# Second-layer attention: moving the softmax division from the Vector engine to GpSimd, with a double-buffered sum

A Trainium2 kernel in raw Bass, reviewed for correctness before it was run.

## The reference

~~~python
import numpy as np
import jax
import jax.numpy as jnp
def _softmax(x, axis=-1):
    return jax.nn.softmax(x, axis=axis)
def _gelu(x):
    return jax.nn.gelu(x, approximate=True)
def _silu(x):
    return jax.nn.silu(x)
def _sigmoid(x):
    return jax.nn.sigmoid(x)
def _layernorm(x, axis=-1, eps=1e-05):
    m = jnp.mean(x, axis=axis, keepdims=True)
    v = jnp.var(x, axis=axis, keepdims=True)
    return (x - m) / jnp.sqrt(v + eps)
def _scatter_add(tgt, idx, src, axis=0):
    return tgt.at[idx].add(src)
def _segment_sum(src, seg, n):
    return jax.ops.segment_sum(src, seg, n)
kernel_name = 'mk_seq_postln_d2_jaxref_r8_0aea3e'
def setup_inputs(seed: int=0):
    np.random.seed(seed)
    _w = jnp.asarray
    def _L0_attn_setup():
        import jax, jax.numpy as jnp
        import numpy as np
        N_HEADS = 16
        SCALE = 8.0
        key = jax.random.key(seed)
        k1, k2, k3, k4 = jax.random.split(key, 4)
        b, n, d_model, inner = (8, 256, 128, 128)
        x = jax.random.normal(k1, (b, n, d_model), dtype=jnp.float32)
        Wqkv = jax.random.normal(k2, (3 * inner, d_model), dtype=jnp.float32) * (1.0 / np.sqrt(d_model))
        Wproj = jax.random.normal(k3, (d_model, inner), dtype=jnp.float32) * (1.0 / np.sqrt(inner))
        bproj = jax.random.normal(k4, (d_model,), dtype=jnp.float32) * 0.01
        return {'x': x, 'Wqkv': Wqkv, 'Wproj': Wproj, 'bproj': bproj}
    _L0_attn_in = _L0_attn_setup()
    def _L0_ffn_setup():
        import jax, jax.numpy as jnp
        import numpy as np
        B, S, D, O, E, K = (4, 256, 128, 128, 8, 2)
        key = jax.random.key(seed)
        ks = jax.random.split(key, 5)
        scale_in = 1.0 / np.sqrt(D)
        x = jax.random.normal(ks[0], (B, S, D), dtype=jnp.float32)
        gate_w = jax.random.uniform(ks[1], (E, D), jnp.float32, -scale_in, scale_in)
        gate_b = jax.random.uniform(ks[2], (E,), jnp.float32, -scale_in, scale_in)
        expert_w = jax.random.uniform(ks[3], (E, D, O), jnp.float32, -scale_in, scale_in)
        expert_b = jax.random.uniform(ks[4], (E, O), jnp.float32, -scale_in, scale_in)
        return {'x': x, 'gate_w': gate_w, 'gate_b': gate_b, 'expert_w': expert_w, 'expert_b': expert_b}
    _L0_ffn_in = _L0_ffn_setup()
    def _L1_attn_setup():
        import jax, jax.numpy as jnp
        import numpy as np
        D = 128
        H = 16
        DH = D // H
        B, N = (4, 128)
        key = jax.random.key(seed)
        k0, k1, k2 = jax.random.split(key, 3)
        x = jax.random.normal(k0, (B, N, D), jnp.float32)
        Wkqv = jax.random.normal(k1, (H, D, 2 * D + DH), jnp.float32) * 0.02
        bkqv = jnp.zeros((H, 2 * D + DH), jnp.float32)
        Wp = jax.random.normal(k2, (D, D), jnp.float32) * 0.02
        bp = jnp.zeros((D,), jnp.float32)
        return {'x': x, 'Wkqv': Wkqv, 'bkqv': bkqv, 'Wp': Wp, 'bp': bp}
    _L1_attn_in = _L1_attn_setup()
    def _L1_ffn_setup():
        import jax, jax.numpy as jnp
        import numpy as np
        E = 8
        K = 2
        D = 128
        H = 342
        B, S = (2, 256)
        def _moe_forward(x, centroid, Wg, bg, W1, b1, W2, b2):
            T = x.shape[0] * x.shape[1]
            xs = x.reshape(T, D)
            d2 = jnp.sum(xs * xs, axis=-1, keepdims=True) + jnp.sum(centroid * centroid, axis=-1)[None, :] - 2.0 * (xs @ centroid.T)
            dist = jnp.sqrt(jnp.maximum(d2, 1e-12))
            w, sel = jax.lax.top_k(dist, K)
            w = jax.nn.softmax(w.astype(jnp.float32), axis=1).astype(x.dtype)
            we = jnp.zeros((T, E), dtype=x.dtype).at[jnp.arange(T)[:, None], sel].add(w)
            out = jnp.zeros_like(xs)
            for e in range(E):
                h = jax.nn.silu(xs @ Wg[e] + bg[e]) * (xs @ W1[e] + b1[e])
                out = out + we[:, e:e + 1] * (h @ W2[e] + b2[e])
            return out.reshape(x.shape)
        key = jax.random.key(seed)
        ks = jax.random.split(key, 9)
        scale = 0.02
        return {'x': jax.random.normal(ks[0], (B, S, D), dtype=jnp.float32), 'centroid': jax.random.normal(ks[1], (E, D), dtype=jnp.float32), 'Wg': jax.random.normal(ks[2], (E, D, H), dtype=jnp.float32) * scale, 'bg': jnp.zeros((E, H), dtype=jnp.float32), 'W1': jax.random.normal(ks[3], (E, D, H), dtype=jnp.float32) * scale, 'b1': jnp.zeros((E, H), dtype=jnp.float32), 'W2': jax.random.normal(ks[4], (E, H, D), dtype=jnp.float32) * scale, 'b2': jnp.zeros((E, D), dtype=jnp.float32)}
    _L1_ffn_in = _L1_ffn_setup()
    _d = {'L0_attn_x': _L0_attn_in['x'], 'L0_attn_Wqkv': _L0_attn_in['Wqkv'], 'L0_attn_Wproj': _L0_attn_in['Wproj'], 'L0_attn_bproj': _L0_attn_in['bproj'], 'L0_ffn_gate_w': _L0_ffn_in['gate_w'], 'L0_ffn_gate_b': _L0_ffn_in['gate_b'], 'L0_ffn_expert_w': _L0_ffn_in['expert_w'], 'L0_ffn_expert_b': _L0_ffn_in['expert_b'], 'L1_attn_Wkqv': _L1_attn_in['Wkqv'], 'L1_attn_bkqv': _L1_attn_in['bkqv'], 'L1_attn_Wp': _L1_attn_in['Wp'], 'L1_attn_bp': _L1_attn_in['bp'], 'L1_ffn_centroid': _L1_ffn_in['centroid'], 'L1_ffn_Wg': _L1_ffn_in['Wg'], 'L1_ffn_bg': _L1_ffn_in['bg'], 'L1_ffn_W1': _L1_ffn_in['W1'], 'L1_ffn_b1': _L1_ffn_in['b1'], 'L1_ffn_W2': _L1_ffn_in['W2'], 'L1_ffn_b2': _L1_ffn_in['b2']}
    _x0 = _d['L0_attn_x']
    _d['L0_attn_x'] = jax.random.normal(jax.random.fold_in(jax.random.key(seed), 1), (16, 512, 128), dtype=_x0.dtype)
    del _x0
    return _d
def reference(L0_attn_x, L0_attn_Wqkv, L0_attn_Wproj, L0_attn_bproj, L0_ffn_gate_w, L0_ffn_gate_b, L0_ffn_expert_w, L0_ffn_expert_b, L1_attn_Wkqv, L1_attn_bkqv, L1_attn_Wp, L1_attn_bp, L1_ffn_centroid, L1_ffn_Wg, L1_ffn_bg, L1_ffn_W1, L1_ffn_b1, L1_ffn_W2, L1_ffn_b2):
    def _L0_attn_ref(x, Wqkv, Wproj, bproj):
        import jax, jax.numpy as jnp
        import numpy as np
        N_HEADS = 16
        SCALE = 8.0
        b, n, _ = x.shape
        qkv = jnp.einsum('bnm,fm->bnf', x, Wqkv)
        qkv = qkv.reshape(b, n, N_HEADS, -1)
        dh = qkv.shape[3] // 3
        q, k, v = (qkv[..., :dh], qkv[..., dh:2 * dh], qkv[..., 2 * dh:])
        scores = jnp.einsum('bnhd,bngd->bnhg', q, k) / SCALE
        attn = jax.nn.softmax(scores, axis=-1)
        out = jnp.einsum('bnhg,bngd->bnhd', attn, v)
        out = out.reshape(b, n, -1)
        return jnp.einsum('bni,mi->bnm', out, Wproj) + bproj
    def _L0_ffn_ref(x, gate_w, gate_b, expert_w, expert_b):
        import jax, jax.numpy as jnp
        import numpy as np
        B, S, D, O, E, K = (4, 256, 128, 128, 8, 2)
        logits = jnp.einsum('bsd,ed->bse', x, gate_w) + gate_b
        if K < E:
            topv, topi = jax.lax.top_k(logits, K)
            keep = jax.nn.one_hot(topi, E, dtype=jnp.float32).sum(axis=-2)
            logits = jnp.where(keep > 0, logits, -jnp.inf)
        gate_score = jax.nn.softmax(logits, axis=-1)
        expert_out = jnp.einsum('bsd,edo->bseo', x, expert_w) + expert_b
        out = jnp.einsum('bseo,bse->bso', expert_out, gate_score)
        return out
    def _L1_attn_ref(x, Wkqv, bkqv, Wp, bp):
        import jax, jax.numpy as jnp
        import numpy as np
        D = 128
        H = 16
        DH = D // H
        B, N = (4, 128)
        Bm, Nm, Dm = x.shape
        y = jnp.einsum('bnd,hde->bhne', x, Wkqv) + bkqv[None, :, None, :]
        k = y[..., :Dm]
        q = y[..., Dm:2 * Dm]
        v = y[..., 2 * Dm:]
        A = jnp.einsum('bhnd,bhmd->bhnm', q, k) / jnp.sqrt(jnp.float32(Dm))
        mask = jnp.tril(jnp.ones((Nm, Nm), dtype=bool))
        A = jnp.where(mask[None, None], A, -jnp.inf)
        A = jax.nn.softmax(A, axis=-1)
        sa = jnp.einsum('bhnm,bhmd->bnhd', A, v).reshape(Bm, Nm, Dm)
        return sa @ Wp + bp
    def _L1_ffn_ref(x, centroid, Wg, bg, W1, b1, W2, b2):
        import jax, jax.numpy as jnp
        import numpy as np
        E = 8
        K = 2
        D = 128
        H = 342
        B, S = (2, 256)
        def _moe_forward(x, centroid, Wg, bg, W1, b1, W2, b2):
            T = x.shape[0] * x.shape[1]
            xs = x.reshape(T, D)
            d2 = jnp.sum(xs * xs, axis=-1, keepdims=True) + jnp.sum(centroid * centroid, axis=-1)[None, :] - 2.0 * (xs @ centroid.T)
            dist = jnp.sqrt(jnp.maximum(d2, 1e-12))
            w, sel = jax.lax.top_k(dist, K)
            w = jax.nn.softmax(w.astype(jnp.float32), axis=1).astype(x.dtype)
            we = jnp.zeros((T, E), dtype=x.dtype).at[jnp.arange(T)[:, None], sel].add(w)
            out = jnp.zeros_like(xs)
            for e in range(E):
                h = jax.nn.silu(xs @ Wg[e] + bg[e]) * (xs @ W1[e] + b1[e])
                out = out + we[:, e:e + 1] * (h @ W2[e] + b2[e])
            return out.reshape(x.shape)
        return _moe_forward(x, centroid, Wg, bg, W1, b1, W2, b2)
    x = L0_attn_x
    x = _layernorm(x + _L0_attn_ref(x, L0_attn_Wqkv, L0_attn_Wproj, L0_attn_bproj), axis=-1)
    x = _layernorm(x + _L0_ffn_ref(x, L0_ffn_gate_w, L0_ffn_gate_b, L0_ffn_expert_w, L0_ffn_expert_b), axis=-1)
    x = _layernorm(x + _L1_attn_ref(x, L1_attn_Wkqv, L1_attn_bkqv, L1_attn_Wp, L1_attn_bp), axis=-1)
    x = _layernorm(x + _L1_ffn_ref(x, L1_ffn_centroid, L1_ffn_Wg, L1_ffn_bg, L1_ffn_W1, L1_ffn_b1, L1_ffn_W2, L1_ffn_b2), axis=-1)
    return x
_drawn_inputs = setup_inputs
def setup_inputs(seed=0):
    import zlib
    import numpy as np
    out = dict(_drawn_inputs(seed))
    spreads = {'L1_attn_bkqv': (0.0, 0.372),
     'L1_attn_bp': (0.0, 0.1),
     'L1_ffn_bg': (0.0, 0.8),
     'L1_ffn_b1': (0.0, 0.8),
     'L1_ffn_b2': (0.0, 0.447)}
    factors = {'L1_attn_Wkqv': 8.0,
     'L1_attn_Wp': 2.737,
     'L1_ffn_Wg': 7.464,
     'L1_ffn_W1': 7.396,
     'L1_ffn_W2': 6.721}
    for name, (base, spread) in spreads.items():
        noise = np.random.default_rng([zlib.crc32(name.encode()), seed]).standard_normal(out[name].shape)
        drawn = base * np.exp(spread * noise) if base else spread * noise
        out[name] = jnp.asarray(drawn.astype(out[name].dtype))
    for name, factor in factors.items():
        out[name] = (out[name] * factor).astype(out[name].dtype)
    return out
~~~

## The kernel before

This version passed the check below.

Parts that the change does not touch are left out, as marked.

~~~python
from contextlib import ExitStack
import concourse.bass as bass
from concourse import mybir
ALU = mybir.AluOpType
ACT = mybir.ActivationFunctionType
F32 = mybir.dt.float32
BF16 = mybir.dt.bfloat16
F16 = mybir.dt.float16
U32 = mybir.dt.uint32
I32 = mybir.dt.int32
AX_X = mybir.AxisListType.X
P = 128
H = 16
DH = P // H
E = 8
EPS = 1e-5
MASKED = -1e30
def when(eng, semaphore, count):
    if not isinstance(count, int) or count > 0:
        eng.wait_ge(semaphore, count)
def wait_alone(eng, semaphore, count, passed):
    eng.wait_ge(semaphore, count)
# ... lines 23 to 34 left out
def layer0(nc, sh, xT_in, wqkv, wproj, bproj, gate_w, gate_b, expert_w, expert_b, wv1, keep):
    x_all, xT_all, v_all, ident, ones = keep
    NP = sh.tiles // 2
    HH = H * H
    sems = []
    with ExitStack() as ctx:
        def sb(name, shape, dt=F32):
            return ctx.enter_context(nc.sbuf_tensor(name, shape, dt))
        def pb(name):
            return ctx.enter_context(nc.psum_tensor(name, [P, 4 * P], F32))
        def sem(name):
            sems.append(nc.alloc_semaphore(name))
# ... lines 47 to 122 left out
        NWEIGHTS = 8
        GATE_STEPS = 8
# ... lines 125 to 140 left out
        with nc.Block() as block:
# ... lines 142 to 178 left out
            def _(pool):
# ... lines 180 to 190 left out
                def by_head(t):
                    return t[:, :].rearrange("p (h g) -> p h g", g=H)
                def normalise(u, j):
                    s = 2 * u + j
                    pool.wait_ge(recips_ready, s + 1)
                    when(pool, pv_multiplied, 2 * s)
                    pool.tensor_tensor(by_head(probs), by_head(exps),
                                       exp_rec[:, :].unsqueeze(2).to_broadcast([P, 2 * H, H]),
                                       ALU.mult).then_inc(probs_ready, 1)
                def pv_products(u, j, a):
                    s = 2 * u + j
                    pool.wait_ge(probs_ready, s + 1)
                    when(pool, pv_summed, 2 * (s - 1) + a + 1)
                    pool.tensor_tensor(
# ... lines 205 to 207 left out
                        kv[j][:, (2 * a + 1) * P:(2 * a + 2) * P].rearrange("p (g d) -> p g d", d=DH)
                        .unsqueeze(2).to_broadcast([P, H, H, DH]), ALU.mult).then_inc(pv_multiplied, 1)
                def pairs(t):
                    return t[:, :].rearrange("p (a c) -> p a c", c=2)
                def inverse1(u, j):
# ... lines 213 to 219 left out
                    pool.wait_ge(var1_ready, 2 * s + 1)
                    pool.tensor_tensor(rstd1[:, :], var1[:, :], minus_half[:, :], ALU.pow).then_inc(rstd1_made, 1)
                    pool.wait_ge(rstd1_made, s + 1)
                    pool.wait_ge(var1_ready, 2 * (s + 1))
                    pool.tensor_tensor(shift1[:, :], mean1[:, :], rstd1[:, :], ALU.mult).then_inc(shift1_ready, 1)
                def inverse2(u, j):
                    s = 2 * u + j
# ... lines 227 to 232 left out
                    pool.wait_ge(var2_ready, 2 * s + 1)
                    pool.tensor_tensor(rstd2[:, :], var2[:, :], minus_half[:, :], ALU.pow).then_inc(rstd2_made, 1)
                    pool.wait_ge(rstd2_made, s + 1)
                    pool.wait_ge(var2_ready, 2 * (s + 1))
                    pool.tensor_tensor(shift2[:, :], mean2[:, :], rstd2[:, :], ALU.mult).then_inc(shift2_ready, 1)
                def step(u, j, part):
                    if part[2]:
# ... lines 240 to 372 left out
            def _(act):
# ... lines 374 to 409 left out
                def apply_gates(u, j, a, half):
# ... lines 411 to 414 left out
                    for e in range(4 * half, 4 * half + 4):
                        last = act.activation(tile(gated[a], e), tile(ps_y[half], e % 4), ACT.Copy,
                                              scale=gates[:, a * E + e:a * E + e + 1])
                    last.then_inc(gated_ready, 1)
                def copy_gT(u, j):
                    s = 2 * u + j
# ... lines 421 to 483 left out
            def _(dve):
# ... lines 485 to 487 left out
                def moments_1(u, j):
# ... lines 489 to 495 left out
                    for a in range(2):
                        wait_alone(dve, stats1_made, 2 * s + a + 1, passed)
                        dve.bn_aggr(tile(mv1, a, 2), tile(stats1, a, 6)).then_inc(moments1, 1)
                def moments_2(u, j):
# ... lines 500 to 506 left out
                    for a in range(2):
                        wait_alone(dve, stats2_made, 2 * s + a + 1, passed)
                        dve.bn_aggr(tile(mv2, a, 2), tile(stats2, a, 6)).then_inc(moments2, 1)
                def qk_products(u, j, a):
# ... lines 511 to 513 left out
                    dve.tensor_tensor(
                        tile(qk_prod, a, HH * DH).rearrange("p (h g d) -> p h g d", h=H, g=H),
                        ps_qkv[a][:, 0:P].rearrange("p (h d) -> p h d", h=H).unsqueeze(2)
                        .to_broadcast([P, H, H, DH]),
                        kv[j][:, 2 * a * P:(2 * a + 1) * P].rearrange("p (g d) -> p g d", g=H)
                        .unsqueeze(1).to_broadcast([P, H, H, DH]), ALU.mult).then_inc(qk_multiplied, 1)
                def gate(u, j):
                    s = 2 * u + j
                    base = GATE_STEPS * s
                    dve.wait_ge(logits_ps, s + 1)
                    when(dve, gates_ready, s)
                    dve.sem_inc(passed, 1)
                    for a in range(2):
                        dve.max(tile(top, a, 8), tile(ps_logits, a, E)).then_inc(tops_found, 1)
                    wait_alone(dve, tops_found, 2 * (s + 1), passed)
                    for a in range(2):
                        dve.max_index(tile(top_idx, a, 8), tile(top, a, 8), tile(ps_logits, a, E))\
# ... lines 531 to 538 left out
                    dve.tensor_tensor(picked[:, :].rearrange("p (a e r) -> p a e r", a=2, r=2),
                                      iota[:, :].rearrange("p (a e r) -> p a e r", a=2, r=2),
                                      index.unsqueeze(2).to_broadcast(by_rank), ALU.is_equal).then_inc(gate_step, 1)
                    dve.wait_ge(gate_step, base + 4)
                    weights = ps_gw.rearrange("p (a r) -> p a r", r=2)
                    dve.reciprocal(weights[:, :, 0], ps_gden).then_inc(gate_step, 1)
                    dve.wait_ge(gate_step, base + 6)
                    dve.tensor_tensor(weights[:, :, 1], gexp[:, :], weights[:, :, 0], ALU.mult).then_inc(gate_step, 1)
                    dve.wait_ge(gate_step, base + 7)
                    dve.tensor_tensor(weighted[:, :].rearrange("p (a e r) -> p a e r", a=2, r=2),
                                      picked[:, :].rearrange("p (a e r) -> p a e r", a=2, r=2),
                                      weights.unsqueeze(2).to_broadcast(by_rank), ALU.mult).then_inc(gate_step, 1)
                    dve.wait_ge(gate_step, base + 8)
                    when(dve, gT_ps, s)
                    when(dve, gated_ready, 4 * s)
                    dve.sem_inc(passed, 1)
                    dve.tensor_reduce(gates[:, :].rearrange("p (a e) -> p a e", a=2),
                                      weighted[:, :].rearrange("p (a e r) -> p a e r", a=2, r=2), AX_X, ALU.add)\
                       .then_inc(gates_ready, 1)
                def qk_sums(u, j):
                    s = 2 * u + j
                    dve.wait_ge(qk_multiplied, 2 * (s + 1))
                    when(dve, scores_shifted, 2 * s)
                    dve.tensor_reduce(ps_scores[:, :], by_head(qk_prod[:, :], DH), AX_X, ALU.add)\
                       .then_inc(scores_summed, 1)
                def find_max(u, j):
# ... lines 565 to 567 left out
                def shift_scores(u, j):
# ... lines 569 to 571 left out
                    for a in range(2):
                        dve.tensor_tensor(by_head(tile(shifted, a, HH)), by_head(tile(ps_scores, a, HH)),
                                          tile(score_max, a, H).unsqueeze(2).to_broadcast([P, H, H]),
                                          ALU.subtract).then_inc(scores_shifted, 1)
                def exp_sums(u, j):
                    s = 2 * u + j
                    when(dve, recips_ready, s)
                    for a in range(2):
                        dve.wait_ge(exps_ready, 2 * s + a + 1)
                        dve.tensor_reduce(tile(exp_sum, a, H), by_head(tile(exps, a, HH)), AX_X, ALU.add)\
                           .then_inc(exps_summed, 1)
                def exp_recips(u, j):
                    s = 2 * u + j
                    dve.wait_ge(exps_summed, 2 * (s + 1))
                    when(dve, probs_ready, s)
                    dve.reciprocal(exp_rec[:, :], exp_sum[:, :]).then_inc(recips_ready, 1)
                def step(u, j, part):
                    if part[3]:
# ... lines 590 to 600 left out
                        shift_scores(u, j)
                        exp_sums(u, j)
                        exp_recips(u, j)
                steps(dve, step)
    nc.clear_and_free_semaphores(sems)
    nc.all_engine_barrier()
def attention1(nc, sh, wqT, wkT, bq, keep, sa_all):
    xT_all, v_all, ident = keep
    S, B = sh.seq, sh.blocks
    NK = sh.batches * H
    PV = DH + 1
    PARTS = 3
    RAISE = 2.0 ** 15
    SCALE = float(P) ** -0.5
    with ExitStack() as ctx:
        def sb(name, shape, dt=F32):
            return ctx.enter_context(nc.sbuf_tensor(name, shape, dt))
        def sem(name):
            return ctx.enter_context(nc.semaphore(name))
        wq = sb("wq_sb", [P, H * P])
        wk = sb("wk_sb", [P, H * P])
        bq_sb = sb("bq_sb", [P, H])
        m_all = sb("m_all", [P, H * P])
        mb_all = sb("mb_all", [P, H])
        m_head = [sb(f"m_head{j}", [P, P]) for j in range(2)]
        mask = sb("mask", [P, S])
        qm = [sb(f"qm{j}", [P, S]) for j in range(2)]
        neg_max = sb("neg_max", [P, B])
        probs = [sb(f"p{i}", [P, (i + 1) * P]) for i in range(B)]
        groups = ((3,), (2, 0), (1,))
        width = [sum(i + 1 for i in group) * P for group in groups]
        group_of = {3: (0, 0), 2: (1, 0), 0: (1, 3 * P), 1: (2, 0)}
        leadT = [sb(f"leadT{g}", [P, n], F16) for g, n in enumerate(width)]
        restT = [sb(f"restT{g}", [P, n], F16) for g, n in enumerate(width)]
        v_parts = [sb(f"v_parts{j}", [P, B * PARTS * PV], BF16) for j in range(2)]
        v_rest = sb("v_rest", [P, B * PV])
        out_sum, recip = sb("out_sum", [P, B * PV]), sb("recip", [P, B])
        ps_low, ps_s2, ps_s3, ps_t0, ps_t1 = (
            ctx.enter_context(nc.psum_tensor(name, [P, S], F32)) for name in ("ps_low", "ps_s2", "ps_s3", "ps_t0", "ps_t1"))
        ps_s = (ps_low[:, 2 * P:3 * P], ps_low[:, 0:2 * P], ps_s2[:, 0:3 * P], ps_s3[:, :])
        ps_t = (ps_t0, ps_t1, ps_t0)
        ps_m = (ps_low, ps_s2, ps_s3, ps_t0)
        ps_qm = ctx.enter_context(nc.psum_tensor("ps_qm", [P, S], F32))
        ps_o = ctx.enter_context(nc.psum_tensor("ps_o", [P, S], F32))
        out_ps = ps_o[:, 0:B * PARTS * PV].rearrange("p (i n) -> p i n", n=PARTS * PV)
        weights_in = sem("b_weights_in")
        consts_zeroed, consts_made = sem("b_consts_zeroed"), sem("b_consts_made")
        m_ps, m_sb = sem("m_ps"), sem("m_sb")
        mb_ps, mb_sb = sem("mb_ps"), sem("mb_sb")
        m_head_ready = sem("m_head_ready")
        qm_ps, qm_sb = sem("qm_ps"), sem("qm_sb")
        scores_ps = {i: sem(f"scores_ps{i}") for i in (1, 2, 3)}
        max_ready = [sem(f"max_ready{i}") for i in range(B)]
        probs_ready = [sem(f"probs_ready{i}") for i in range(B)]
        pT_ps = [sem(f"pT_ps{g}") for g in range(3)]
        lead_ready = [sem(f"lead_ready{g}") for g in range(3)]
        rest_ready = [sem(f"rest_ready{g}") for g in range(3)]
        v_rest_step, v_parts_ready, out_summed = sem("v_rest_step"), sem("v_parts_ready"), sem("out_summed")
        passed, passed_dve = sem("b_passed"), sem("b_passed_dve")
        out_ready_ps = sem("out_ready_ps")
        recips_ready, out_ready = sem("b_recips_ready"), sem("out_ready")
        def steps(step):
            def one(k):
                step(k // 2, k % 2, k + 1 < NK, k >= 1, k < NK)
            def run(eng):
                for k in range(4):
                    one(k)
                with eng.Fori(1, NK // 4 - 1) as v:
                    for j in range(4):
                        step(2 * v + j // 2, j % 2, True, True, True)
                for k in range(NK - 4, NK + 1):
                    one(k)
            return run
        def before(u, j, k):
            return u + (j - k) // 2, (j - k) % 2
        sa_steps = sa_all[:, :].rearrange("p (k i c) -> p k i c", i=B, c=DH)
        def sequence(u):
            return u // (H // 2)
        with nc.Block() as block:
            @block.sync
            def _(sp):
                sp.dma_start(wq[:, :], wqT).then_inc(weights_in, 16)
                sp.dma_start(wk[:, :], wkT).then_inc(weights_in, 16)
                sp.dma_start(bq_sb[:, :], bq).then_inc(weights_in, 16)
            @block.gpsimd
            def _(pool):
                pool.memset(mask[:, :], 0.0).then_inc(consts_zeroed, 1)
                pool.wait_ge(consts_zeroed, 1)
                pool.affine_select(out=mask[:, 3 * P:4 * P], in_=mask[:, 3 * P:4 * P], compare_op=ALU.is_ge,
                                   fill=MASKED, base=0, pattern=[[-1, P]], channel_multiplier=1)\
                    .then_inc(consts_made, 1)
                pool.wait_ge(m_sb, H // 4)
                def load_head(u, j):
                    k = 2 * u + j
                    when(pool, qm_ps, k - 1)
                    pool.tensor_copy(m_head[j][:, :], m_all[:, bass.ds((k % H) * P, P)])\
                        .then_inc(m_head_ready, 1)
                def split_values(u, j):
                    k = 2 * u + j
                    parts = v_parts[j][:, :].rearrange("p (i s c) -> p i s c", s=PARTS, c=PV)
                    rest = v_rest[:, :].rearrange("p (i c) -> p i c", c=PV)
                    values = v_all[:, bass.ds(k * B * PV, B * PV)].rearrange("p (i c) -> p i c", c=PV)
                    when(pool, out_ready_ps, k - 1)
                    pool.sem_inc(passed, 1)
                    pool.tensor_copy(parts[:, :, 0, :], values).then_inc(v_parts_ready, 1)
                    wait_alone(pool, v_parts_ready, 3 * k + 1, passed)
                    pool.tensor_tensor(rest, values, parts[:, :, 0, :], ALU.subtract).then_inc(v_rest_step, 1)
                    wait_alone(pool, v_rest_step, k + 1, passed)
                    pool.tensor_copy(parts[:, :, 1, :], rest).then_inc(v_parts_ready, 1)
                    pool.wait_ge(v_parts_ready, 3 * k + 2)
                    pool.tensor_tensor(parts[:, :, 2, :], rest, parts[:, :, 1, :], ALU.subtract)\
                        .then_inc(v_parts_ready, 1)
                def step(u, j, nxt, last, this):
                    if nxt:
                        load_head(*before(u, j, -1))
                        split_values(*before(u, j, -1))
                load_head(0, 0)
                split_values(0, 0)
                steps(step)(pool)
            @block.tensor
            def _(pe):
                pe.wait_ge(weights_in, 48)
                for g in range(H // 4):
                    for h in range(4 * g, 4 * g + 4):
                        mm = pe.matmul(ps_m[g][:, (h % 4) * P:(h % 4 + 1) * P], wq[:, h * P:(h + 1) * P],
                                       wk[:, h * P:(h + 1) * P], start=True, stop=True)
                    mm.then_inc(m_ps, 1)
                for h in range(H):
                    mm = pe.matmul(ps_qm[:, h:h + 1], wk[:, h * P:(h + 1) * P], bq_sb[:, h:h + 1],
                                   start=True, stop=True)
                mm.then_inc(mb_ps, 1)
                pe.wait_ge(m_sb, H // 4)
                pe.wait_ge(mb_sb, 1)
                def queries(u, j):
                    k = 2 * u + j
                    pe.wait_ge(m_head_ready, k + 1)
                    when(pe, qm_sb, k)
                    pe.matmul(ps_qm[:, :], m_head[j][:, :], xT_all[:, bass.ds(sequence(u) * S, S)],
                              start=True, stop=True).then_inc(qm_ps, 1)
                def scores(u, j, i):
                    k = 2 * u + j
                    pe.wait_ge(qm_sb, k + 1)
                    for n in ((1, 0) if i == 1 else (i,)):
                        when(pe, probs_ready[n], k)
                        mm = pe.matmul(ps_s[n], qm[j][:, n * P:(n + 1) * P],
                                       xT_all[:, bass.ds(sequence(u) * S, (n + 1) * P)], start=True, stop=True)
                    mm.then_inc(scores_ps[i], 1)
                def turn(u, j, g):
                    k = 2 * u + j
                    if g == 0:
                        when(pe, rest_ready[2], k)
                    if g == 1:
                        when(pe, rest_ready[1], k)
# ... lines 754 to 762 left out
                def weighted_values(u, j):
                    k = 2 * u + j
                    pe.wait_ge(v_parts_ready, 3 * (k + 1))
                    when(pe, out_summed, k)
                    for i in (3, 2, 0, 1):
                        g, at = group_of[i]
                        pe.wait_ge(rest_ready[g], k + 1)
                        for n in range(i + 1):
                            for part in (leadT[g], restT[g]):
                                mm = pe.matmul(out_ps[:, i, :], part[:, at + n * P:at + (n + 1) * P],
                                               v_parts[j][:, n * PARTS * PV:(n + 1) * PARTS * PV],
                                               start=(n == 0 and part is leadT[g]), stop=(n == i and part is restT[g]))
                    mm.then_inc(out_ready_ps, 1)
                def step(u, j, nxt, last, this):
                    b = before(u, j, 1)
                    if last:
                        turn(*b, 0)
                    if this:
                        scores(u, j, 3)
                    if last:
                        turn(*b, 1)
                    if this:
                        scores(u, j, 2)
                    if last:
                        turn(*b, 2)
                    if nxt:
                        queries(*before(u, j, -1))
                    if this:
                        scores(u, j, 1)
                    if last:
                        weighted_values(*b)
                queries(0, 0)
                steps(step)(pe)
            @block.scalar
            def _(act):
# ... lines 798 to 817 left out
                def copy_lead(u, j, g):
# ... lines 819 to 821 left out
                    act.activation(leadT[g][:, :], ps_t[g][:, 0:width[g]], ACT.Copy, scale=RAISE)\
                       .then_inc(lead_ready[g], 1)
                def step(u, j, nxt, last, this):
                    b = before(u, j, 1)
                    if last:
                        copy_lead(*b, 0)
                        copy_lead(*b, 1)
                    if this:
                        exponentials(u, j, 3)
                    if last:
                        copy_lead(*b, 2)
                    if this:
                        exponentials(u, j, 2)
                    if nxt:
                        copy_queries(*before(u, j, -1))
                    if this:
                        exponentials(u, j, 1)
                        exponentials(u, j, 0)
                copy_queries(0, 0)
                steps(step)(act)
            @block.vector
            def _(dve):
                dve.wait_ge(consts_made, 1)
                def mask_and_max(u, j, i):
                    k = 2 * u + j
                    n = (i + 1) * P
                    wait_alone(dve, scores_ps[max(i, 1)], k + 1, passed_dve)
                    dve.tensor_tensor_reduce(out=ps_s[i], in0=ps_s[i], in1=mask[:, S - n:S],
                                             scale=-1.0, scalar=3e38, op0=ALU.add, op1=ALU.min,
                                             accum_out=neg_max[:, i:i + 1]).then_inc(max_ready[i], 1)
                def take_rest(u, j, g):
                    k = 2 * u + j
                    dve.wait_ge(lead_ready[g], k + 1)
                    when(dve, out_ready_ps, k)
                    dve.scalar_tensor_tensor(out=restT[g][:, :], in0=ps_t[g][:, 0:width[g]], scalar=RAISE,
                                             in1=leadT[g][:, :], op0=ALU.mult, op1=ALU.subtract)\
                       .then_inc(rest_ready[g], 1)
                def normalise(u, j):
                    k = 2 * u + j
                    sums = out_sum[:, :].rearrange("p (i c) -> p i c", c=PV)
                    dve.wait_ge(out_ready_ps, k + 1)
                    when(dve, out_ready, k)
                    dve.tensor_reduce(sums, out_ps.rearrange("p i (s c) -> p i c s", s=PARTS), AX_X, ALU.add)\
                       .then_inc(out_summed, 1)
                    dve.wait_ge(out_summed, k + 1)
                    dve.reciprocal(recip[:, :], sums[:, :, DH]).then_inc(recips_ready, 1)
                    dve.wait_ge(recips_ready, k + 1)
                    dve.tensor_tensor(sa_steps[:, bass.ds(k, 1), :, :].rearrange("p k i c -> p (k i) c"),
                                      sums[:, :, 0:DH], recip[:, :].unsqueeze(2).to_broadcast([P, B, DH]),
                                      ALU.mult).then_inc(out_ready, 1)
                def step(u, j, nxt, last, this):
                    b = before(u, j, 1)
                    if last:
                        take_rest(*b, 0)
                    if this:
                        mask_and_max(u, j, 3)
                    if last:
                        take_rest(*b, 1)
                    if this:
                        mask_and_max(u, j, 2)
                    if last:
                        take_rest(*b, 2)
                    if this:
                        mask_and_max(u, j, 1)
                        mask_and_max(u, j, 0)
                    if last:
                        normalise(*b)
                steps(step)(dve)
def skewed(eng, n, begin, ahead, depth, stride, step):
    def one(s):
        step(s // stride, s % stride, lambda p: 0 <= s - p < n)
    whole = (n - ahead - begin) // stride * stride
    for s in range(begin):
        one(s)
    first, j0 = begin // stride, begin % stride
    with eng.Fori(first, first + whole // stride) as u:
        for j in range(j0, j0 + stride):
            step(u + j // stride, j % stride, lambda p: True)
    for s in range(begin + whole, n + depth):
        one(s)
def earlier(u, j, p, stride=2):
    return u + (j - p) // stride, (j - p) % stride
ROW = P + 1
NOWHERE = 1 << 22
def route1(nc, sh, wp, bp, bv1, cT, keep, sa_all, routing, expert_loads):
    x_all, ident, ones = keep
    rows_dram, squares_all, tile_expert, tile_row = routing
    B, S = sh.blocks, sh.seq
    NG, NT, LIST, TILES = sh.batches, sh.tiles, sh.list_rows, sh.listed_tiles
    with ExitStack() as ctx:
        def sb(name, shape, dt=F32):
            return ctx.enter_context(nc.sbuf_tensor(name, shape, dt))
        def sem(name):
            return ctx.enter_context(nc.semaphore(name))
        wp_sb, bp_sb = sb("wp_sb", [P, P]), sb("bp_sb", [1, P])
        bv_sb, bias = sb("bv_sb", [P, 1]), sb("r_bias", [1, P])
        cT_sb, cT2, csq_in, csq = sb("cT_sb", [P, E]), sb("cT2", [P, E]), sb("csq_in", [P, E]), sb("csq", [1, E])
        ones_col = sb("ones_col", [P, 1])
        iota = sb("r_iota", [P, B * E])
        list_base = sb("list_base", [P, E])
        place_in_tile = sb("place_in_tile", [P, 1])
        minus_half = sb("r_minus_half", [P, B])
        before16, ones16 = sb("before16", [P, P], BF16), sb("ones16", [P, P], BF16)
# ... lines 925 to 945 left out
        def pb(name):
            return ctx.enter_context(nc.psum_tensor(name, [P, S], F32))
# ... lines 948 to 961 left out
        pads_ready, pads_scattered, table_step = sem("pads_ready"), sem("pads_scattered"), sem("table_step")
        passed, sp_passed, pool_passed = sem("r_passed"), sem("r_sp_passed"), sem("r_pool_passed")
        slot_step = sem("slot_step")
        NORM = 2 * B + 2
        PICK = 2 * B + 4
        PLACE = 4
# ... lines 968 to 971 left out
        def by_tile(t, n):
            return t[:, :].rearrange("p (i c) -> p i c", c=n)
        sa_groups = sa_all[:, :].rearrange("p (g h i c) -> p g h i c", h=H, i=B, c=DH)
        with nc.Block() as block:
            @block.sync
# ... lines 977 to 998 left out
            def _(pool):
# ... lines 1000 to 1020 left out
                def inverse3(u, j):
                    g = 2 * u + j
                    pool.wait_ge(norm3_step, NORM * (g + 1))
                    pool.tensor_tensor(rstd3[:, :], var3[:, :], minus_half[:, :], ALU.pow).then_inc(rstd3_ready, 1)
                def scatter(u, j):
                    g = 2 * u + j
# ... lines 1027 to 1159 left out
            def _(dve):
                dve.wait_ge(weights_in, 64)
                dve.wait_ge(consts_made, 9)
                dve.tensor_scalar(cT2[:, :], cT_sb[:, :], -2.0, None, ALU.mult).then_inc(c_squared, 1)
                dve.tensor_tensor(csq_in[:, :], cT_sb[:, :], cT_sb[:, :], ALU.mult).then_inc(c_squared, 1)
                dve.tensor_copy(base[:, :], list_base[:, :]).then_inc(c_ready, 1)
                dve.wait_ge(csq_ps, 1)
# ... lines 1167 to 1169 left out
                def residual(u, j):
# ... lines 1171 to 1176 left out
                    for i in range(B):
                        dve.bn_stats(blk(stats3, i, 6), blk(r3, i)).then_inc(norm3_step, 1)
                    wait_alone(dve, norm3_step, NORM * g + 1 + B, passed)
                    for i in range(B):
                        dve.bn_aggr(blk(mv3, i, 2), blk(stats3, i, 6)).then_inc(norm3_step, 1)
# ... lines 1182 to 1184 left out
                def norm3(u, j):
# ... lines 1186 to 1190 left out
                    for i in range(B):
                        dve.tensor_scalar(blk(x3[j], i), blk(r3, i), mv3[:, 2 * i:2 * i + 1], rstd3[:, i:i + 1],
                                          ALU.subtract, ALU.mult).then_inc(x3_ready, 1)
                def square_distances(u, j):
                    g = 2 * u + j
# ... lines 1196 to 1276 left out
                dve.wait_ge(table_step, 5)
                dve.tensor_tensor_scan(end, one, tiles, 0.0, ALU.mult, ALU.add).then_inc(table_step, 1)
                dve.tensor_scalar(jump, tiles, float(-P), float(LIST), ALU.mult, ALU.add).then_inc(table_step, 1)
                dve.wait_ge(table_step, 7)
                by_expert = passed_end[:, :].rearrange("p (e n) -> p e n", e=E)
                dve.tensor_tensor(by_expert, number[:, :].unsqueeze(1).to_broadcast([1, E, TILES]),
                                  end.unsqueeze(2).to_broadcast([1, E, TILES]), ALU.is_ge).then_inc(table_step, 1)
                dve.wait_ge(table_step, 8)
                dve.tensor_tensor(end_terms[:, :].rearrange("p (e n) -> p e n", e=E), by_expert,
                                  jump.unsqueeze(2).to_broadcast([1, E, TILES]), ALU.mult).then_inc(table_step, 1)
                expert_f, moved, row_f = (sum_f[:, n * TILES:(n + 1) * TILES] for n in range(3))
                dve.tensor_reduce(expert_f, passed_end[:, :].rearrange("p (e n) -> p n e", e=E), AX_X, ALU.add)\
# ... lines 1289 to 1298 left out
def experts1(nc, sh, weights, ident, routing, dist_all, results):
    wg_sb, w1_sb, w2_sb, bg_sb, b1_sb, b2_sb = weights
    rows_dram, squares_all, tile_expert, tile_row = routing
    C, CH, HID, TILES, LIST = sh.chunks, sh.chunk, sh.hidden, sh.listed_tiles, sh.list_rows
    with ExitStack() as ctx:
        def sb(name, shape, dt=F32):
            return ctx.enter_context(nc.sbuf_tensor(name, shape, dt))
        def sem(name):
            return ctx.enter_context(nc.semaphore(name))
# ... lines 1308 to 1310 left out
        R = 8
# ... lines 1312 to 1319 left out
        def pb(name):
            return ctx.enter_context(nc.psum_tensor(name, [P, 4 * P], F32))
# ... lines 1322 to 1336 left out
        with nc.Block() as block:
# ... lines 1338 to 1356 left out
            def _(pool):
# ... lines 1358 to 1365 left out
                def distances(g):
                    pool.tensor_tensor(dist_all[:, bass.ds(g * D2, D2)], squares_all[:, bass.ds(g * D2, D2)],
                                       half[:, :], ALU.pow).then_inc(dist_ready, 1)
                def step(u, r, alive):
                    if alive(2):
# ... lines 1371 to 1464 left out
            def _(dve):
# ... lines 1466 to 1477 left out
                def multiply(u, r):
# ... lines 1479 to 1482 left out
                    when(dve, hT_ps, n - 1)
                    dve.tensor_tensor(hid[j][:, :], up[j][:, :], silu[j][:, :], ALU.mult).then_inc(hid_ready, 1)
                def finish(u, r):
                    n = R * u + r
# ... lines 1487 to 1499 left out
def combine1(nc, sh, x_all, dist_all, results, out):
    B, S, NG = sh.blocks, sh.seq, sh.batches
    with ExitStack() as ctx:
        def sb(name, shape, dt=F32):
            return ctx.enter_context(nc.sbuf_tensor(name, shape, dt))
        def sem(name):
            return ctx.enter_context(nc.semaphore(name))
# ... lines 1507 to 1522 left out
        NORM = 2 * B + 3
# ... lines 1524 to 1529 left out
        with nc.Block() as block:
# ... lines 1531 to 1587 left out
            def _(dve):
# ... lines 1589 to 1592 left out
                dve.wait_ge(weights_step, 1)
                dve.reciprocal(weights[:, :, 0], wden[:, :]).then_inc(weights_step, 1)
                dve.wait_ge(weights_step, 2)
                dve.tensor_tensor(weights[:, :, 1], wexp[:, :], weights[:, :, 0], ALU.mult).then_inc(weights_step, 1)
                def add(u, j):
                    g = 4 * u + j
# ... lines 1599 to 1608 left out
                    for i in range(B):
                        dve.bn_stats(blk(stats, i, 6), blk(r4[j % 2], i)).then_inc(norm_step, 1)
                    wait_alone(dve, norm_step, base + 2 + B, passed)
                    for i in range(B):
                        dve.bn_aggr(blk(mv[j % 2], i, 2), blk(stats, i, 6)).then_inc(norm_step, 1)
# ... lines 1614 to 1618 left out
                def norm(u, j):
# ... lines 1620 to 1622 left out
                    for i in range(B):
                        dve.tensor_scalar(blk(x4[j % 2], i), blk(r4[j % 2], i), mv[j % 2][:, 2 * i:2 * i + 1],
                                          rstd[j % 2][:, i:i + 1], ALU.subtract, ALU.mult).then_inc(x4_ready, 1)
                def step(u, j, alive):
                    if alive(0):
# ... lines 1628 to 1631 left out
def two_layers(nc, sh, xT, wqkv, wproj, bproj, gate_w, gate_b, expert_w, expert_b, wqT, wkT, bq, wv1, bv1,
               wp, bp, cT, wg, bg, w1, b1, w2, b2, out):
    with ExitStack() as ctx:
        def sb(name, shape):
            return ctx.enter_context(nc.sbuf_tensor(name, shape, F32))
# ... lines 1637 to 1640 left out
        tile_expert = ctx.enter_context(nc.sbuf_tensor("tile_expert", [1, sh.listed_tiles], I32))
        tile_row = ctx.enter_context(nc.sbuf_tensor("tile_row", [1, sh.listed_tiles], I32))
        with ExitStack() as two_stages:
            xT_all = two_stages.enter_context(nc.sbuf_tensor("xT_all", [P, sh.tokens], F32))
            v_all = two_stages.enter_context(nc.sbuf_tensor("v_all", [P, sh.tiles * H * (DH + 1)], F32))
            layer0(nc, sh, xT, wqkv, wproj, bproj, gate_w, gate_b, expert_w, expert_b, wv1,
                   (x_all, xT_all, v_all, ident, ones))
            sa_all = ctx.enter_context(nc.sbuf_tensor("sa_all", [P, sh.tokens], F32, side="right"))
            attention1(nc, sh, wqT, wkT, bq, (xT_all, v_all, ident), sa_all)
        rows_dram = nc.dram_tensor("rows_dram", [E * sh.list_rows + E * P, ROW], F32).ap()
        results = nc.dram_tensor("results", [2 * sh.tokens, P], F32).ap()
        routing = (rows_dram, squares_all, tile_expert, tile_row)
        with ExitStack() as expert_stages:
            def sb2(name, shape):
                return expert_stages.enter_context(nc.sbuf_tensor(name, shape, F32))
# ... lines 1656 to 1697 left out
def kernel(**inputs):
# ... lines 1699 to 1707 left out
    for name, a in laid_out(inputs).items():
        arrays[f"in_{name}"] = a
        args.append(nc.dram_tensor(f"in_{name}", a.shape, _mybir.dt.from_np(a.dtype), kind="ExternalInput").ap())
    out = nc.dram_tensor("out_x", (batch * seq, P), _mybir.dt.float32, kind="ExternalOutput").ap()
# ... lines 1712 to 1715 left out
~~~

## The change

The change takes work off the Vector engine in the per-head loop of `attention1`. Vector now only folds the three value parts out of PSUM into `out_sum[j]`. GpSimd then raises the denominators to the power -1 against a constant tile `minus_one` and multiplies the head's output into `sa_all`. `out_sum` gets two buffers, so Vector can sum head k while GpSimd still divides head k-1.

~~~diff
--- before.py
+++ after.py
@@ -633,9 +633,10 @@
         leadT = [sb(f"leadT{g}", [P, n], F16) for g, n in enumerate(width)]
         restT = [sb(f"restT{g}", [P, n], F16) for g, n in enumerate(width)]
         v_parts = [sb(f"v_parts{j}", [P, B * PARTS * PV], BF16) for j in range(2)]
         v_rest = sb("v_rest", [P, B * PV])
-        out_sum, recip = sb("out_sum", [P, B * PV]), sb("recip", [P, B])
+        out_sum = [sb(f"out_sum{j}", [P, B * PV]) for j in range(2)]
+        recip, minus_one = sb("recip", [P, B]), sb("minus_one", [P, B])
         ps_low, ps_s2, ps_s3, ps_t0, ps_t1 = (
             ctx.enter_context(nc.psum_tensor(name, [P, S], F32)) for name in ("ps_low", "ps_s2", "ps_s3", "ps_t0", "ps_t1"))
         ps_s = (ps_low[:, 2 * P:3 * P], ps_low[:, 0:2 * P], ps_s2[:, 0:3 * P], ps_s3[:, :])
         ps_t = (ps_t0, ps_t1, ps_t0)
@@ -684,9 +685,10 @@
                 sp.dma_start(bq_sb[:, :], bq).then_inc(weights_in, 16)
             @block.gpsimd
             def _(pool):
                 pool.memset(mask[:, :], 0.0).then_inc(consts_zeroed, 1)
-                pool.wait_ge(consts_zeroed, 1)
+                pool.memset(minus_one[:, :], -1.0).then_inc(consts_zeroed, 1)
+                pool.wait_ge(consts_zeroed, 2)
                 pool.affine_select(out=mask[:, 3 * P:4 * P], in_=mask[:, 3 * P:4 * P], compare_op=ALU.is_ge,
                                    fill=MASKED, base=0, pattern=[[-1, P]], channel_multiplier=1)\
                     .then_inc(consts_made, 1)
                 pool.wait_ge(m_sb, H // 4)
@@ -709,12 +711,24 @@
                     pool.tensor_copy(parts[:, :, 1, :], rest).then_inc(v_parts_ready, 1)
                     pool.wait_ge(v_parts_ready, 3 * k + 2)
                     pool.tensor_tensor(parts[:, :, 2, :], rest, parts[:, :, 1, :], ALU.subtract)\
                         .then_inc(v_parts_ready, 1)
+                def divide(u, j):
+                    k = 2 * u + j
+                    sums = out_sum[j][:, :].rearrange("p (i c) -> p i c", c=PV)
+                    wait_alone(pool, out_summed, k + 1, passed)
+                    when(pool, out_ready, k)
+                    pool.tensor_tensor(recip[:, :], sums[:, :, DH], minus_one[:, :], ALU.pow).then_inc(recips_ready, 1)
+                    pool.wait_ge(recips_ready, k + 1)
+                    pool.tensor_tensor(sa_steps[:, bass.ds(k, 1), :, :].rearrange("p k i c -> p (k i) c"),
+                                       sums[:, :, 0:DH], recip[:, :].unsqueeze(2).to_broadcast([P, B, DH]),
+                                       ALU.mult).then_inc(out_ready, 1)
                 def step(u, j, nxt, last, this):
                     if nxt:
                         load_head(*before(u, j, -1))
                         split_values(*before(u, j, -1))
+                    if last:
+                        divide(*before(u, j, 1))
                 load_head(0, 0)
                 split_values(0, 0)
                 steps(step)(pool)
             @block.tensor
@@ -855,21 +869,15 @@
                     when(dve, out_ready_ps, k)
                     dve.scalar_tensor_tensor(out=restT[g][:, :], in0=ps_t[g][:, 0:width[g]], scalar=RAISE,
                                              in1=leadT[g][:, :], op0=ALU.mult, op1=ALU.subtract)\
                        .then_inc(rest_ready[g], 1)
-                def normalise(u, j):
+                def sum_parts(u, j):
                     k = 2 * u + j
-                    sums = out_sum[:, :].rearrange("p (i c) -> p i c", c=PV)
+                    sums = out_sum[j][:, :].rearrange("p (i c) -> p i c", c=PV)
                     dve.wait_ge(out_ready_ps, k + 1)
-                    when(dve, out_ready, k)
+                    when(dve, out_ready, k - 1)
                     dve.tensor_reduce(sums, out_ps.rearrange("p i (s c) -> p i c s", s=PARTS), AX_X, ALU.add)\
                        .then_inc(out_summed, 1)
-                    dve.wait_ge(out_summed, k + 1)
-                    dve.reciprocal(recip[:, :], sums[:, :, DH]).then_inc(recips_ready, 1)
-                    dve.wait_ge(recips_ready, k + 1)
-                    dve.tensor_tensor(sa_steps[:, bass.ds(k, 1), :, :].rearrange("p k i c -> p (k i) c"),
-                                      sums[:, :, 0:DH], recip[:, :].unsqueeze(2).to_broadcast([P, B, DH]),
-                                      ALU.mult).then_inc(out_ready, 1)
                 def step(u, j, nxt, last, this):
                     b = before(u, j, 1)
                     if last:
                         take_rest(*b, 0)
@@ -884,9 +892,9 @@
                     if this:
                         mask_and_max(u, j, 1)
                         mask_and_max(u, j, 0)
                     if last:
-                        normalise(*b)
+                        sum_parts(*b)
                 steps(step)(dve)
 def skewed(eng, n, begin, ahead, depth, stride, step):
     def one(s):
         step(s // stride, s % stride, lambda p: 0 <= s - p < n)
~~~

## The check

The check is the build for the chip, then a run in the instruction-level simulator with its race detector on. The run must end, and the outputs must be finite and agree with the reference within bounds. The ways it can end:

A. it passes
B. a data race: two accesses to the same memory (SBUF, PSUM or DRAM) that nothing orders, a PSUM bank conflict among them
C. a semaphore race: a wait that different increments can meet, or an increment or clear that is not ordered with a wait and can change what the wait sees
D. deadlock or hang: instructions wait on each other for ever, whether the build finds the cycle, the simulator stops, or the run times out
E. NaN or inf turns up in an output or on the way
F. wrong values: finite, but they differ from the reference by more than the check allows
G. a read of memory that was never written or still holds another tile's data, or an access out of bounds
H. the build refuses the kernel: no space, an operand or instruction that the hardware rules do not allow, or a check of the builder such as low-precision accumulation
I. the chip stops the program with an error

## The review, before the run

`NK = sh.batches * H` is 256. Iteration k is one head of one sequence, and `divide(k)` and `sum_parts(k)` both run in step k+1.

**`out_sum[j]`, the riskiest buffer.** Vector writes it in `sum_parts`. GpSimd reads it twice, in the pow and in the multiply.
- Read after write: `wait_alone(pool, out_summed, k + 1, passed)`. Vector adds one per k, so k+1 means that `sum_parts(k)` has finished. The multiply comes later in GpSimd order.
- Write after read: the last user of `out_sum[j]` is `divide(k-2)`. Its multiply, the second reader, raises `out_ready` to k-1, and Vector waits `when(dve, out_ready, k - 1)`. For k = 0 and 1 the count is -1 or 0 and `when` skips it, which is right because both buffers are fresh.

The offset k-1 matches two buffers exactly.

**`recip`, one buffer.** The pow of k must follow the multiply of k-1, and `when(pool, out_ready, k)` orders that. The multiply waits on `recips_ready` at k+1. Both self-waits refer to instructions already issued.

**`minus_one`.** The two memsets each add one to `consts_zeroed`, and `pool.wait_ge(consts_zeroed, 2)` can only be met by both. Every `divide` follows that wait on the same engine.

**PSUM.** `ps_o` is still read only by Vector's `tensor_reduce`. PE overwrites it after `when(pe, out_summed, k)`, as before. GpSimd touches only SBUF operands; PSUM would be forbidden to it.

**Lost self-waits on Vector.** The removed waits on `out_summed` and `recips_ready` also ordered Vector against itself.
- `neg_max` and `ps_s` are protected through `probs_ready`, the score matmuls and `scores_ps`.
- `restT` is protected by `out_ready_ps`.
- The two writes of one `out_sum[j]` are ordered through GpSimd.

None of these needs the removed waits.

**Deadlock.** In step k GpSimd runs `load_head(k+1)`, `split_values(k+1)`, then `divide(k-1)`.
- `divide(k-1)` needs the end of Vector step k, which needs `weighted_values(k-1)` in PE step k.
- That PE step contains `queries(k+1)`, which needs `load_head(k+1)`. This is issued before both the blocking `split_values(k+1)` and the `divide`.
- `load_head(k+1)` sits behind `divide(k-2)`, which needs only PE and Vector step k-1.
- `sum_parts(k-1)` needs `out_ready` at k-2, from `divide(k-3)` in GpSimd step k-2.

Every edge goes to an earlier step or earlier within the step, so there is no cycle.

**Trip counts.** The prologue runs steps 0 to 3, the loop 4 to 251, the tail 252 to 256. `last` is true from step 1, so `divide` covers 0 to 255. In the loop `before(u, 0, 1)` gives (u-1, 1), so `out_sum[j]` parity agrees on both engines. At step 256 only `last` holds, and the final division runs.

**Shapes and legality.** `sums[:, :, DH]`, `minus_one` and `recip` are all [P, 4] float32. The multiply keeps its old access patterns. GpSimd already runs `ALU.pow` with a constant tile in `inverse1`. It already uses step-0 broadcasts, and register-offset outputs in `distances`. The added SBUF is about 160 bytes per partition against roughly 175 KiB counted in visible buffers.

**Numerics.** The denominator is at least about 2^15 because the lead parts are scaled by `RAISE` and the maximum is subtracted. It is at most about 2^24, so pow(-1) is finite. Its rounding is comparable to the old reciprocal, and the scale cancels.

**Least trust.** The last `sa_all` writer is now GpSimd, and `route1` relies on the end of the Block to order it. The old Vector writer relied on the same boundary. A clash of the new names with a hidden tensor is a remote chance.

Chances: A 91%, B 2%, C 1%, D 1%, E 1%, F 1%, G 1%, H 2%, I 0%.

Forecast: A

## The result

The version passed the check. It also gave the right result on a Trainium2 chip.

## An earlier try

An earlier version of this change failed with a data race:

~~~text
RaceCondition: Single-core race (core 0)
WRITE(recip) without proper synchronization with prior op READ(recip) which is Pool instruction #2155, but this WRITE is only synchronized with Pool instructions through #2154.
Prior Instruction I-3199 :  PL TensorTensor wait:S[b_recips_ready]>=254 out=[dt.float32@sa_all_set+8096:[[8192, 128], [1, 32]]] in=[dt.float32@out_sum1_set:[[36, 128], [9, 4], [1, 8]], dt.float32@recip_set:[[4, 128], [1, 4], [0, 8]]] op=AluOpType.mult  update:S[out_ready]++1
Current Instruction I-3201 :  PL TensorTensor wait:S[out_summed]>=255 out=[dt.float32@recip_set:[[4, 128], [1, 4]]] in=[dt.float32@out_sum0_set+8:[[36, 128], [9, 4]], dt.float32@minus_one_set:[[4, 128], [1, 4]]] op=AluOpType.pow  update:S[b_recips_ready]++1
~~~

From that version to this one:

~~~diff
--- before.py
+++ after.py
@@ -709,19 +709,20 @@
                     pool.tensor_tensor(rest, values, parts[:, :, 0, :], ALU.subtract).then_inc(v_rest_step, 1)
                     wait_alone(pool, v_rest_step, k + 1, passed)
                     pool.tensor_copy(parts[:, :, 1, :], rest).then_inc(v_parts_ready, 1)
                     pool.wait_ge(v_parts_ready, 3 * k + 2)
                     pool.tensor_tensor(parts[:, :, 2, :], rest, parts[:, :, 1, :], ALU.subtract)\
                         .then_inc(v_parts_ready, 1)
                 def divide(u, j):
                     k = 2 * u + j
                     sums = out_sum[j][:, :].rearrange("p (i c) -> p i c", c=PV)
-                    pool.wait_ge(out_summed, k + 1)
+                    wait_alone(pool, out_summed, k + 1, passed)
+                    when(pool, out_ready, k)
                     pool.tensor_tensor(recip[:, :], sums[:, :, DH], minus_one[:, :], ALU.pow).then_inc(recips_ready, 1)
                     pool.wait_ge(recips_ready, k + 1)
                     pool.tensor_tensor(sa_steps[:, bass.ds(k, 1), :, :].rearrange("p k i c -> p (k i) c"),
                                        sums[:, :, 0:DH], recip[:, :].unsqueeze(2).to_broadcast([P, B, DH]),
                                        ALU.mult).then_inc(out_ready, 1)
                 def step(u, j, nxt, last, this):
                     if nxt:
                         load_head(*before(u, j, -1))
                         split_values(*before(u, j, -1))
~~~

## Which parts matter

Each of these was run through the same check:

- the change without its part at lines 688 to 688 (from `pool.wait_ge(consts_zeroed, 1)`) of the kernel before: read memory that it had not written, or went out of bounds ("RuntimeError: Attempt to read data for sbuf tensor minus_one (id: 98) accessed memory that's potentially conflicting with /   - pv_prod (line 42, ")

## Why

The version passed. The place that decided the earlier try is the single-buffered `recip`.

**`recip` across heads.** In `divide`, the pow writes `recip` and the multiply reads it. The next head's pow overwrites it on the same engine. The race detector does not accept program order on GpSimd as ordering for this pair.

The earlier try had only `pool.wait_ge(out_summed, k + 1)` before the pow, and it failed with a race on `recip`. The message gives the heads:
- The reader waits for `b_recips_ready` at 254, so it is the multiply of k = 253. Its output offset 8096 is 253 × 32.
- The writer waits for `out_summed` at 255, so it is the pow of k = 254.

`out_summed` could not cover that read. On `out_ready`, `sum_parts(254)` waits for no more than 253, which is the multiply of k = 252.

The head number fits the step structure. There are 256 heads (8192 columns / 32), and `nxt` is false from step 255 on. Up to step 254, `split_values` runs between one multiply and the next pow. It contains waits on GpSimd's own later work, such as `pool.wait_ge(v_parts_ready, 3 * k + 2)`. The message's "through #2154" suggests that the detector lets a wait on a later instruction cover earlier ones, so those waits would have hidden the gap. In step 255, `divide(254)` follows `divide(253)` with nothing between. That the gap was hidden earlier is a reading of the message and the code, not a separate run.

The passing version adds `when(pool, out_ready, k)`. The multiply of k-1 raises `out_ready` to k, so the pow cannot start before that read is done. For k = 0 the wait is rightly skipped. The same edit turned the first wait into `wait_alone`. What that form adds to the plain wait lies in lines left out; whether it is needed was not run.

**`recip` within a head.** `pool.wait_ge(recips_ready, k + 1)` orders the pow before the multiply.

**`out_sum[j]`.** Vector writes it, and GpSimd reads it in the pow and the multiply. `wait_alone(pool, out_summed, k + 1, passed)` orders the reads after the write. `when(dve, out_ready, k - 1)` orders the next write after the multiply of k-2, the last reader of the same buffer. With a smaller count this wait would no longer cover that read (not run).

**`minus_one`.** The run without the part at line 688 drops the memset together with the new wait. It ended in a read of memory it had not written, naming `minus_one` and `pv_prod`. The source line 42 named there is the allocation helper of `layer0`, so the bytes still counted as an earlier stage's tensor. That proves the memset is needed. It does not test `pool.wait_ge(consts_zeroed, 2)` by itself (not run).

**PSUM.** In the lines shown, `ps_o` is still read by Vector alone, and PE still waits `when(pe, out_summed, k)` before it refills the bank.

**Numerics.** The result agreed with the reference, so pow with exponent -1 is accurate enough here in place of `reciprocal`.

The evidence does not settle whether the kernel became faster, nor which of the other waits could be dropped.

## On a chip

The result was right on a Trainium2 chip, so the rounding of the pow and this order of engines held in that run; one right run does not prove every timing. The Trainium skill's "GPSIMD Engine Reference" says that consecutive Pool instructions are no barrier between the Q7 cores and that each core serves its own 16 partitions. `recip` is written and read on the same partitions; whether the earlier try's race would have shown on a chip was not run.

## The review in hindsight

The forecast was right. The deciding step was "The pow of k must follow the multiply of k-1, and `when(pool, out_ready, k)` orders that." This is the line the earlier try lacked, and its absence was the reported race. The review treated two instructions on one engine as needing a semaphore and matched the count k to the multiply of k-1.

The check that both memsets must finish before any `divide` also touched a needed part: without it the run read unwritten memory. The offset k-1 for the two `out_sum` buffers was derived correctly.

One small gap: the review accounts for the waits but never says what the `passed` argument of `wait_alone` does. The rest of that helper lies in lines left out, so it could not be settled by reading. The passing run shows that its use here does no harm under the check, not what it does.

## What to carry to other kernels

When work moves to another engine, list again every single-buffered scratch tile it takes along, and find the wait that holds the next write back until the last read on that same engine is done. Check this in the tail steps too, where neighbouring work drops out and with it any waits that happened to cover the gap; the earlier try's race was reported at heads 253 and 254 of 256. A new constant tile needs its own write before first use, as the run without the memset shows.
